# MoE half: row scaling moved from the expert input to the output gate, with the late-tile and per-expert schedules on the ScalarE, VectorE and SP queues reordered to match

A Trainium2 kernel in raw Bass, reviewed for correctness before it was run.

## The reference

~~~python
import numpy as np
import jax
import jax.numpy as jnp
def _softmax(x, axis=-1):
    return jax.nn.softmax(x, axis=axis)
def _gelu(x):
    return jax.nn.gelu(x, approximate=True)
def _silu(x):
    return jax.nn.silu(x)
def _sigmoid(x):
    return jax.nn.sigmoid(x)
def _layernorm(x, axis=-1, eps=1e-05):
    m = jnp.mean(x, axis=axis, keepdims=True)
    v = jnp.var(x, axis=axis, keepdims=True)
    return (x - m) / jnp.sqrt(v + eps)
def _scatter_add(tgt, idx, src, axis=0):
    return tgt.at[idx].add(src)
def _segment_sum(src, seg, n):
    return jax.ops.segment_sum(src, seg, n)
kernel_name = 'mk_metaformer_d1_conv_nhwc1024_r4_0f139f'
def setup_inputs(seed: int=0):
    np.random.seed(seed)
    _w = jnp.asarray
    def _rec_inputs():
        import jax
        import jax.numpy as jnp
        _gk = jax.random.key(seed)
        x = -0.000125 + 0.9999 * jax.random.normal(jax.random.fold_in(_gk, 1), (8, 16, 16, 256), jnp.float32)
        return x
    x = _rec_inputs()
    def _L0_conv_setup():
        import jax, jax.numpy as jnp
        import numpy as np
        B, H, W, D = (8, 16, 16, 256)
        def _dist(n, dtype):
            i = jnp.arange(n)
            return jnp.square(i[:, None] - i[None, :]).astype(dtype)
        key = jax.random.key(seed)
        ks = jax.random.split(key, 10)
        s = 0.02
        return {'x': jax.random.normal(ks[0], (B, H, W, D), dtype=jnp.float32), 'Wq': jax.random.normal(ks[1], (D, D), dtype=jnp.float32) * s, 'bq': jnp.zeros((D,), dtype=jnp.float32), 'Wk': jax.random.normal(ks[2], (D, D), dtype=jnp.float32) * s, 'bk': jnp.zeros((D,), dtype=jnp.float32), 'Wv': jax.random.normal(ks[3], (D, D), dtype=jnp.float32) * s, 'bv': jnp.zeros((D,), dtype=jnp.float32), 'Wo': jax.random.normal(ks[4], (D, D), dtype=jnp.float32) * s, 'bo': jnp.zeros((D,), dtype=jnp.float32), 'sigma': jnp.ones((1,), dtype=jnp.float32)}
    _L0_conv_all = _L0_conv_setup()
    _L0_conv_in = {k: v for k, v in _L0_conv_all.items() if k in ('Wq', 'bq', 'Wk', 'bk', 'Wv', 'bv', 'Wo', 'bo', 'sigma')}
    del _L0_conv_all
    def _L0_ffn_setup():
        import jax, jax.numpy as jnp
        import numpy as np
        CAPACITY_FACTOR = 1.0
        def _top1_gate(x2d, wg):
            S, _ = x2d.shape
            E = wg.shape[1]
            C = int(CAPACITY_FACTOR * S / E)
            logits = x2d @ wg
            gates = jax.nn.softmax(logits, axis=-1)
            idx = jnp.argmax(gates, axis=-1)
            mask = jax.nn.one_hot(idx, E, dtype=jnp.int32)
            loc = jnp.cumsum(mask, axis=0) - 1
            me = jnp.mean(gates, axis=0)
            ce = jnp.mean(mask.astype(gates.dtype), axis=0)
            l_aux = E * jnp.sum(me * ce)
            mask = mask * (loc < C).astype(jnp.int32)
            gate_s = jnp.sum(gates * mask, axis=-1)
            loc_s = jnp.sum(loc * mask, axis=-1)
            loc_oh = jax.nn.one_hot(loc_s, C, dtype=gates.dtype)
            combine = (gate_s[:, None] * mask.astype(gates.dtype))[:, :, None] * loc_oh[:, None, :]
            dispatch = (combine > 0).astype(gates.dtype)
            return (l_aux, combine, dispatch)
        key = jax.random.key(seed)
        k1, k2, k3, k4 = jax.random.split(key, 4)
        s, b, m, E, ffn = (512, 4, 256, 8, 1024)
        x = jax.random.normal(k1, (s, b, m), dtype=jnp.float32)
        wg = jax.random.normal(k2, (m, E), dtype=jnp.float32) * 0.02
        w1 = jax.random.normal(k3, (E, m, ffn), dtype=jnp.float32) * 0.02
        w2 = jax.random.normal(k4, (E, ffn, m), dtype=jnp.float32) * 0.02
        return {'x': x, 'wg': wg, 'w1': w1, 'w2': w2}
    _L0_ffn_all = _L0_ffn_setup()
    _L0_ffn_in = {k: v for k, v in _L0_ffn_all.items() if k in ('wg', 'w1', 'w2')}
    del _L0_ffn_all
    return {'x': x, 'L0_conv_Wq': _L0_conv_in['Wq'], 'L0_conv_bq': _L0_conv_in['bq'], 'L0_conv_Wk': _L0_conv_in['Wk'], 'L0_conv_bk': _L0_conv_in['bk'], 'L0_conv_Wv': _L0_conv_in['Wv'], 'L0_conv_bv': _L0_conv_in['bv'], 'L0_conv_Wo': _L0_conv_in['Wo'], 'L0_conv_bo': _L0_conv_in['bo'], 'L0_conv_sigma': _L0_conv_in['sigma'], 'L0_ffn_wg': _L0_ffn_in['wg'], 'L0_ffn_w1': _L0_ffn_in['w1'], 'L0_ffn_w2': _L0_ffn_in['w2']}
def reference(x, L0_conv_Wq, L0_conv_bq, L0_conv_Wk, L0_conv_bk, L0_conv_Wv, L0_conv_bv, L0_conv_Wo, L0_conv_bo, L0_conv_sigma, L0_ffn_wg, L0_ffn_w1, L0_ffn_w2):
    import jax
    import jax.numpy as jnp
    def _L0_conv_ref(x, Wq, bq, Wk, bk, Wv, bv, Wo, bo, sigma):
        import jax, jax.numpy as jnp
        import numpy as np
        B, H, W, D = (8, 16, 16, 256)
        def _dist(n, dtype):
            i = jnp.arange(n)
            return jnp.square(i[:, None] - i[None, :]).astype(dtype)
        b, h, w, d = x.shape
        gw = 1.0 / (2.0 * jnp.square(sigma))
        q = jnp.einsum('bhwd,ed->bhwe', x, Wq) + bq
        k = jnp.einsum('bhwd,ed->bhwe', x, Wk) + bk
        v = jnp.einsum('bhwd,ed->bhwe', x, Wv) + bv
        r_qk = jnp.einsum('bhwd,bhkd->bhwk', q, k) - gw[0] * _dist(w, x.dtype)
        r_attn = jax.nn.softmax(r_qk, axis=-1)
        r_out = jnp.einsum('bhwk,bhkd->bhwd', r_attn, v)
        c_qk = jnp.einsum('bhwd,bgwd->bwhg', q, k) - gw[0] * _dist(h, x.dtype)
        c_attn = jax.nn.softmax(c_qk, axis=-1)
        c_out = jnp.einsum('bwhg,bgwd->bhwd', c_attn, v)
        out = r_out + c_out
        return jnp.einsum('bhwd,ed->bhwe', out, Wo) + bo
    def _L0_ffn_ref(x, wg, w1, w2):
        import jax, jax.numpy as jnp
        import numpy as np
        CAPACITY_FACTOR = 1.0
        def _top1_gate(x2d, wg):
            S, _ = x2d.shape
            E = wg.shape[1]
            C = int(CAPACITY_FACTOR * S / E)
            logits = x2d @ wg
            gates = jax.nn.softmax(logits, axis=-1)
            idx = jnp.argmax(gates, axis=-1)
            mask = jax.nn.one_hot(idx, E, dtype=jnp.int32)
            loc = jnp.cumsum(mask, axis=0) - 1
            me = jnp.mean(gates, axis=0)
            ce = jnp.mean(mask.astype(gates.dtype), axis=0)
            l_aux = E * jnp.sum(me * ce)
            mask = mask * (loc < C).astype(jnp.int32)
            gate_s = jnp.sum(gates * mask, axis=-1)
            loc_s = jnp.sum(loc * mask, axis=-1)
            loc_oh = jax.nn.one_hot(loc_s, C, dtype=gates.dtype)
            combine = (gate_s[:, None] * mask.astype(gates.dtype))[:, :, None] * loc_oh[:, None, :]
            dispatch = (combine > 0).astype(gates.dtype)
            return (l_aux, combine, dispatch)
        s, b, m = x.shape
        x2d = x.reshape(-1, m)
        l_aux, combine, dispatch = _top1_gate(x2d, wg)
        combine = combine[:, None]
        dispatch = dispatch[:, None]
        xr = x2d[:, None, :]
        dispatched = jnp.einsum('szfc,szm->zfcm', dispatch, xr)
        E = w1.shape[0]
        di = dispatched.reshape(E, -1, m)
        h = jax.nn.relu(jnp.einsum('ecm,emh->ech', di, w1))
        eo = jnp.einsum('ech,ehm->ecm', h, w2)
        eo = eo[None]
        out = jnp.einsum('szfc,zfcm->sm', combine, eo)
        return out.reshape(s, b, m)
    def _gn(v, G=32, eps=1e-05):
        B_, H_, W_, C_ = v.shape
        g = v.reshape(B_, H_, W_, G, C_ // G)
        m = jnp.mean(g, axis=(1, 2, 4), keepdims=True)
        s = jnp.var(g, axis=(1, 2, 4), keepdims=True)
        return ((g - m) / jnp.sqrt(s + eps)).reshape(v.shape)
    def _ln_c(v, eps=1e-06):
        m = jnp.mean(v, axis=-1, keepdims=True)
        s = jnp.var(v, axis=-1, keepdims=True)
        return (v - m) / jnp.sqrt(s + eps)
    def _ln_t(v, eps=1e-05):
        m = jnp.mean(v, axis=-1, keepdims=True)
        s = jnp.var(v, axis=-1, keepdims=True)
        return (v - m) / jnp.sqrt(s + eps)
    def _to_tokens(v):
        B_, H_, W_, C_ = v.shape
        return v.reshape(B_, H_ * W_, C_)
    def _from_tokens(t, like):
        return t.reshape(like.shape)
    x = x + _L0_conv_ref(_ln_c(x), L0_conv_Wq, L0_conv_bq, L0_conv_Wk, L0_conv_bk, L0_conv_Wv, L0_conv_bv, L0_conv_Wo, L0_conv_bo, L0_conv_sigma)
    t = _to_tokens(x)
    t = t + _L0_ffn_ref(_ln_t(t), L0_ffn_wg, L0_ffn_w1, L0_ffn_w2)
    x = _from_tokens(t, x)
    return x
_drawn_inputs = setup_inputs
def setup_inputs(seed=0):
    import zlib
    import numpy as np
    out = dict(_drawn_inputs(seed))
    spreads = {'L0_conv_bq': (0.0, 0.295),
     'L0_conv_bk': (0.0, 0.8),
     'L0_conv_bv': (0.0, 0.1),
     'L0_conv_bo': (0.0, 0.1)}
    factors = {}
    for name, (base, spread) in spreads.items():
        noise = np.random.default_rng([zlib.crc32(name.encode()), seed]).standard_normal(out[name].shape)
        drawn = base * np.exp(spread * noise) if base else spread * noise
        out[name] = jnp.asarray(drawn.astype(out[name].dtype))
    for name, factor in factors.items():
        out[name] = (out[name] * factor).astype(out[name].dtype)
    return out
~~~

## The kernel before

This version passed the check below.

Parts that the change does not touch are left out, as marked.

~~~python
import numpy as np
from contextlib import ExitStack
import concourse.bass as bass
from concourse import mybir
B, HH, WW, D = 8, 16, 16, 256
TB = HH * WW
N = B * TB
P = 128
DC = D // P
NT = N // P
E, F = 8, 1024
CAP = N // E
FC = F // P
EPS_C, EPS_T = 1e-6, 1e-5
EXTRA = E + 2
COL_LOGIT, COL_MEAN, COL_TOK = D, D + E, D + E + 1
VW = D + EXTRA
RW = E * VW
MW = VW + E
NOWHERE = 2 * N
X_GROUPS = ((0, 2), (2, 4), (4, 6), (6, 8), (8, 12), (12, NT))
WARM_UP, WARM_TAIL = 10, 6
EARLY = B - 2
W1_TURNS = (3, 4, 5, 6)
OFF = 1e30
def shape_constants():
# ... lines 27 to 34 left out
    rank = np.tile(E - np.arange(E), (P, 2))
# ... lines 36 to 43 left out
TABLE_W = 3 * P + 3 * TB + 2 * E
# ... lines 45 to 51 left out
class Chain:
    def __init__(self, eng, sem):
        self.eng, self.sem, self.n = eng, sem, 0
    def mark(self, instruction):
        instruction.then_inc(self.sem, 1)
        self.n += 1
    def done(self, instruction=None):
        if instruction is not None:
            self.mark(instruction)
        self.eng.wait_ge(self.sem, self.n)
def build(nc, x, Wq, bq, Wk, bk, Wv, bv, Wo, bo, sigma, wg, w1, w2, tables_in, eye, tokens, slots, out):
    f32, f32r, bf16, i32, u32 = mybir.dt.float32, mybir.dt.float32r, mybir.dt.bfloat16, mybir.dt.int32, mybir.dt.uint32
    ALU, ACT, AX = mybir.AluOpType, mybir.ActivationFunctionType, mybir.AxisListType
    ctx = ExitStack()
    with ctx:
        def sb(name, shape, dt=f32):
            return ctx.enter_context(nc.sbuf_tensor(name, shape, dt))
        def bank(name):
            return ctx.enter_context(nc.psum_tensor(name, [P, 512], f32))
        def sem(name):
            return ctx.enter_context(nc.semaphore(name))
# ... lines 73 to 119 left out
        lmax, rmax = sb("lmax", [P, 2]), sb("rmax", [P, 2])
        ranked = sb("ranked", [P, 2, E])
        chosen = sb("chosen", [P, 2, E], bf16)
        both = sb("both", [P, E], bf16)
        before = [sb(f"before{j}", [P, E], bf16) for j in range(2)]
        counted, loc = sb("counted", [P, 2, E]), sb("loc", [P, 2])
        place_of = [sb(f"place_of{j}", [P, 2]) for j in range(2)]
        slot = [sb(f"slot{j}", [P, 2], i32) for j in range(2)]
        empty = sb("empty", [P, VW])
        ss_t, var_t, rstd_t, nmr_t = (sb(n, [P, 3, 2]) for n in ("ss_t", "var_t", "rstd_t", "nmr_t"))
        ss_g, var_g, rstd_g, nmr_g, gsum, gate_g = (sb(n, [P, NT]) for n in ("ss_g", "var_g", "rstd_g", "nmr_g", "gsum", "gate_g"))
        lmax_g, shift_g = [sb(f"lmax_g{j}", [P, 2]) for j in range(2)], [sb(f"shift_g{j}", [P, 2, E]) for j in range(2)]
        exp_g = [sb(f"exp_g{j}", [P, 2, E]) for j in range(2)]
        xs = [sb(f"xs{j}", [P, 2, D]) for j in range(2)]
        xg_high, xg_low = ([sb(f"xg_{n}{j}", [P, DC, CAP], f32r) for j in range(2)] for n in ("high", "low"))
        w1_high, w1_low = ([sb(f"w1_{n}{j}", [P, DC, F], f32r) for j in range(2)] for n in ("high", "low"))
        w2_high, w2_low = ([sb(f"w2_{n}{j}", [P, FC, D], f32r) for j in range(2)] for n in ("high", "low"))
        h_high, h_low = ([sb(f"h_{n}{j}", [P, FC, CAP], f32r) for j in range(2)] for n in ("high", "low"))
        y = [sb(f"y{j}", [P, 2, D]) for j in range(2)]
        goal = [sb(f"goal{j}", [P, 2], i32) for j in range(2)]
# ... lines 140 to 142 left out
        def two_banks(name):
            return ctx.enter_context(nc.psum_tensor(name, [P, 2, 512], f32))
# ... lines 145 to 185 left out
        q_made, q_high_ready, q_ready = sem("q_made"), sem("q_high_ready"), sem("q_ready")
        s_made, top_ready = sem("s_made"), sem("top_ready")
        v_made, v_ready, pre_ready = sem("v_made"), sem("v_ready"), sem("pre_ready")
        e_ready, u_ready = sem("e_ready"), sem("u_ready")
        pT_made, pT_ready = sem("pT_made"), sem("pT_ready")
        o_made, x2_ready = sem("o_made"), sem("x2_ready")
        before_ready = sem("before_ready")
        chosen_ready, count_made, count_read, slot_ready = (sem(n) for n in ("chosen_ready", "count_made", "count_read", "slot_ready"))
        token_ready = sem("token_ready")
        ss_t_ready, var_t_ready, rstd_t_ready, nmr_t_ready = (sem(n) for n in ("ss_t_ready", "var_t_ready", "rstd_t_ready", "nmr_t_ready"))
        xn2_ready, onehot_ready, xs0_ready, x0_made = sem("xn2_ready"), sem("onehot_ready"), sem("xs0_ready"), sem("x0_made")
        early_in, place_in = sem("early_in"), sem("place_in")
        ss_g_ready, var_g_ready, rstd_g_ready, nmr_g_ready, shift_g_ready, gsum_ready = (sem(n) for n in (
            "ss_g_ready", "var_g_ready", "rstd_g_ready", "nmr_g_ready", "shift_g_ready", "gsum_ready"))
        attn_step, route_step, gate_step, pre_step = sem("attn_step"), sem("route_step"), sem("gate_step"), sem("pre_step")
        xs_ready, gT_made, gT_ready = sem("xs_ready"), sem("gT_made"), sem("gT_ready")
        xg_split, h_made, h_high_ready, h_split = sem("xg_split"), sem("h_made"), sem("h_high_ready"), sem("h_split")
        y_made, y_ready = sem("y_made"), [sem(f"y_ready{j}") for j in range(2)]
        goal_ready = sem("goal_ready")
        pool_passed, dve_passed = sem("pool_passed"), sem("dve_passed")
        block = ctx.enter_context(nc.Block())
        x_view = x.rearrange("b h w d -> (b h w) d").rearrange("(t p) d -> p t d", p=P)
        out_rows = out.rearrange("b h w d -> (b h w) d")
# ... lines 209 to 213 left out
        def matrix(w):
            return w.rearrange("(c p) d -> p c d", p=P)
        def tiles(i):
            return slice(2 * i, 2 * i + 2)
        def x_group(i):
# ... lines 219 to 227 left out
        def w1_high_count(e):
            return (DC * e if e < 2 else DC * e + 4 - DC)
        def slots_landed(e):
            return (slots_in[1 - e], 16) if e < 2 else (slots_in[2], 16 * (E - 2))
        def w1_piece(n):
            return n // 2, slice((n % 2) * (F // 2), (n % 2 + 1) * (F // 2))
        @block.sync
        def _(sp):
# ... lines 236 to 250 left out
            for g in range(3, len(X_GROUPS)):
                load_x(g)
            sp.dma_start(token[:, :], tokens[:, 0:NT]).then_inc(token_in, 16)
            sp.sem_inc(row_free, 4)
            sp.wait_ge(xT_made, 1)
            sp.wait_ge(empty_ready, 1)
            for e in range(E):
                sp.dma_start(slots_view[:, e, :, :], empty[:, None, :].to_broadcast([P, 2, VW])).then_inc(slots_empty, 16)
            sp.wait_ge(m_ready, 1)
            sp.dma_start(w2_in_sb[:, :, :], w2_view[0]).then_inc(w2_in, 16)
            sp.wait_ge(w1_split, 1)
            sp.dma_start(w1_in_sb[:, :, :], w1_view[1]).then_inc(w1_in, 16)
            sp.wait_ge(b_ready, 1)
            sp.dma_start(place_row, tokens[:, NT:NT + CAP]).then_inc(place_in, 16)
            def store_x2(i):
                j, k = i % 2, i // 2
                sp.wait_ge(x2_ready, 2 * i + 2)
                sp.dma_start(out_view[:, tiles(i), :], row[j][:, :, 0:D]).then_inc(x2_stored[j], 16)
                sp.wait_ge(x2_stored[j], 16 * (k + 1))
                sp.sem_inc(row_free, 1)
                sp.wait_ge(row_sent[j], 32 * (k + 1))
                sp.sem_inc(row_free, 1)
            for i in range(EARLY):
                store_x2(i)
            sp.dma_start(sl_early, slots_view[:, 0, :, :]).then_inc(early_in, 16)
            sp.wait_ge(x2_ready, 2 * (B - 1))
            sp.dma_start(out_view[:, tiles(B - 2), :], row[0][:, :, 0:D]).then_inc(x2_stored[0], 16)
            sp.wait_ge(early_in, 16)
            sp.wait_ge(w1_split, 2)
# ... lines 280 to 282 left out
            def load_slots(e, group):
                sp.dma_start(sl[:, tiles(e), :], slots_view[:, e, :, :]).then_inc(slots_in[group], 16)
            load_slots(1, 0)
            sp.wait_ge(xs0_ready, 1)
            load_slots(0, 1)
            for e in range(2, E):
                load_slots(e, 2)
            sp.wait_ge(w2_split, 1)
            sp.wait_ge(first_w2_low, 1)
            sp.dma_start(w2_in_sb[:, :, :], w2_view[1]).then_inc(w2_in, 16)
            sp.sem_inc(y_free, 2)
            for e in range(2, E):
                sp.wait_ge(w2_split, e)
                sp.dma_start(w2_in_sb[:, :, :], w2_view[e]).then_inc(w2_in, 16)
                if e < E - 1:
                    sp.wait_ge(w1_split, e + 1)
                    sp.dma_start(w1_in_sb[:, :, :], w1_view[e + 1]).then_inc(w1_in, 16)
                sp.wait_ge(y_sent[e % 2], 32 * (e // 2))
                sp.sem_inc(y_free, 1)
            for j in range(2):
                sp.wait_ge(y_sent[j], 32 * (E // 2))
        @block.gpsimd
        def _(pool):
            nc.gpsimd.memset(empty[:, :], 0.0).then_inc(token_ready, 1)
            pool.wait_ge(token_ready, 1)
            nc.gpsimd.memset(empty[:, COL_TOK:COL_TOK + 1], float(NOWHERE)).then_inc(empty_ready, 1)
            nc.gpsimd.dma_start(sigma_sb[:, :], sigma[None, :].to_broadcast([P, 1])).then_inc(rows_in, 16)
            nc.gpsimd.dma_start(bo_sb[:, :], bo[None, :].to_broadcast([P, D])).then_inc(rows_in, 16)
            def first_rstd(g):
                a, b = X_GROUPS[g]
                pool.wait_ge(var_ready, g + 1)
                nc.gpsimd.tensor_tensor(rstd[:, a:b], var_eps[:, a:b], minus_half[:, a:b], ALU.pow).then_inc(rstd_ready, 1)
                pool.wait_ge(rstd_ready, g + 1)
                nc.gpsimd.tensor_tensor(nmr[:, a:b], minus_mean[:, a:b], rstd[:, a:b], ALU.mult).then_inc(nmr_ready, 1)
                nc.gpsimd.tensor_tensor(std[:, a:b], var_eps[:, a:b], rstd[:, a:b], ALU.mult).then_inc(std_ready, 1)
            for g in range(2):
                first_rstd(g)
            pool.wait_ge(ones_ready, 1)
            pool.wait_ge(small_in, 32)
            bv_cols_wide, bo_cols_wide = (b[:, :].unsqueeze(2).to_broadcast([P, DC, P]) for b in (bv_sb, bo_cols))
            nc.gpsimd.tensor_tensor(bv_wide[:, :, :], bv_cols_wide, bv_cols_wide, ALU.add)
            nc.gpsimd.tensor_tensor(bo_wide[:, :, :], bo_cols_wide, ones_wide[:, :].unsqueeze(1).to_broadcast([P, DC, P]),
                                    ALU.mult).then_inc(wide_ready, 1)
            first_rstd(2)
            first_rstd(3)
            pool.wait_ge(w1_high_ready, DC)
            nc.gpsimd.tensor_tensor(w1_low[0][:, :, :], w1_in_sb[:, :, :], w1_high[0][:, :, :].bitcast(f32), ALU.subtract).then_inc(w1_split, 1)
            first_rstd(4)
            pre = Chain(pool, pre_step)
            def pre_residual(i):
                j = i % 2
                own = xb[j][:, :, COL_LOGIT:COL_LOGIT + E]
                pool.wait_ge(v_ready, i + 1)
                pool.wait_ge(std_ready, x_group(i) + 1)
                wait(pool, x2_ready, 2 * (i - 1))
                pre.mark(nc.gpsimd.tensor_tensor(own, v_sb[j][:, :, VW:MW], std[:, tiles(i)].unsqueeze(2).to_broadcast([P, 2, E]), ALU.mult))
                nc.gpsimd.tensor_tensor(xb[j][:, :, COL_MEAN], minus_mean[:, tiles(i)], ow[:, E:E + 1].to_broadcast([P, 2]), ALU.add)
                nc.gpsimd.tensor_copy(xb[j][:, :, COL_TOK], token[:, tiles(i)])
                pre.done()
                nc.gpsimd.tensor_tensor(own, own, ow[:, None, 0:E].to_broadcast([P, 2, E]), ALU.add).then_inc(pre_ready, 1)
            def x_and_bias(i):
                pool.wait_ge(xT_high_ready, min(i + 2, B))
                wait(pool, x2_ready, 2 * (i - 1))
                nc.gpsimd.tensor_tensor(xb[i % 2][:, :, 0:D], x_sb[:, tiles(i), :],
                                        obias[:, None, :].to_broadcast([P, 2, D]), ALU.add).then_inc(xb_ready, 1)
            def scatter_rows(i):
                wait_apart(pool, slot_ready, i + 1, pool_passed)
                for t in range(2):
                    nc.gpsimd.indirect_dma_start(
                        slot_rows, bass.IndirectOffsetOnAxis(ap=slot_of(i)[:, t:t + 1].bitcast(u32), axis=0),
                        row_of(i)[:, t, :], None, bounds_check=E * N - 1, oob_is_err=False).then_inc(
                            row_sent_last if i == B - 1 else row_sent[i % 2], 16)
            def second_w1_low(n):
                c, part = w1_piece(n)
                pool.wait_ge(w1_high_ready, DC + n + 1)
                step = nc.gpsimd.tensor_tensor(w1_low[1][:, c, part], w1_in_sb[:, c, part], w1_high[1][:, c, part].bitcast(f32), ALU.subtract)
                if n == 3:
                    step.then_inc(w1_split, 1)
            pool.wait_ge(b_ready, 1)
            x_and_bias(0)
            pool.wait_ge(token_in, 16)
            pre_residual(0)
            x_and_bias(1)
            first_rstd(5)
            pool.wait_ge(slots_empty, 16 * E)
            for i in range(2, B):
                pre_residual(i - 1)
                x_and_bias(i)
                if i in W1_TURNS:
                    second_w1_low(i - W1_TURNS[0])
                scatter_rows(i - 2)
            pre_residual(B - 1)
            def late_rstd(n, rows):
                pool.wait_ge(ss_t_ready, n + 1)
                nc.gpsimd.tensor_scalar(var_t[:, n, :], ss_t[:, n, :], 1.0 / D, EPS_T, ALU.mult, ALU.add).then_inc(var_t_ready, 1)
                pool.wait_ge(var_t_ready, n + 1)
                nc.gpsimd.tensor_tensor(rstd_t[:, n, :], var_t[:, n, :], minus_half[:, 0:2], ALU.pow).then_inc(rstd_t_ready, 1)
                pool.wait_ge(rstd_t_ready, n + 1)
                nc.gpsimd.tensor_tensor(nmr_t[:, n, :], rows[:, :, COL_MEAN], rstd_t[:, n, :], ALU.mult).then_inc(nmr_t_ready, 1)
            late_rstd(0, row[0])
            late_rstd(1, row_last)
            late_rstd(2, sl_early)
            scatter_rows(B - 2)
            scatter_rows(B - 1)
            def split_w2(e, parts):
                for part in parts:
                    pool.wait_ge(w2_high_ready, 2 * e + part + 1)
                    half = slice(part * FC // 2, (part + 1) * FC // 2)
                    step = nc.gpsimd.tensor_tensor(w2_low[e % 2][:, half, :], w2_in_sb[:, half, :], w2_high[e % 2][:, half, :].bitcast(f32), ALU.subtract)
                step.then_inc(w2_split, 1)
            def slot_rstd(e, turn):
                own = tiles(e)
                pool.wait_ge(ss_g_ready, turn)
                nc.gpsimd.tensor_scalar(var_g[:, own], ss_g[:, own], 1.0 / D, EPS_T, ALU.mult, ALU.add).then_inc(var_g_ready, 1)
                pool.wait_ge(var_g_ready, turn)
                nc.gpsimd.tensor_tensor(rstd_g[:, own], var_g[:, own], minus_half[:, 0:2], ALU.pow).then_inc(rstd_g_ready, 1)
                pool.wait_ge(rstd_g_ready, turn)
                nc.gpsimd.tensor_tensor(nmr_g[:, own], sl[:, own, COL_MEAN], rstd_g[:, own], ALU.mult).then_inc(nmr_g_ready, 1)
            def scatter_y(e):
                j = e % 2
                pool.wait_ge(goal_ready, e + 1)
                for c in range(2):
                    if e == E - 1 or c == 0:
                        wait_apart(pool, y_ready[j], e // 2 + 1 + c, pool_passed)
                    nc.gpsimd.indirect_dma_start(
                        out_rows, bass.IndirectOffsetOnAxis(ap=goal[j][:, c:c + 1].bitcast(u32), axis=0),
                        y[j][:, c, :], None, bounds_check=N - 1, oob_is_err=False).then_inc(y_sent[j], 16)
            split_w2(0, [0])
            slot_rstd(1, 1)
            slot_rstd(0, 2)
            slot_rstd(2, 3)
            for j in range(2):
                pool.wait_ge(x2_stored[j], 16 * (B // 2 - j))
            pool.wait_ge(x2_stored_last, 16)
            scatter_y(0)
            split_w2(1, range(2))
# ... lines 419 to 426 left out
        def _(pe):
            def product(out_ap, lhs, rhs, columns, rows):
                for c in range(DC):
                    step = nc.tensor.matmul(out_ap, lhs[:, c, columns], rhs[:, c, rows], start=c == 0, stop=c == DC - 1)
                return step
            def three_passes(out_ap, stationary, moving, last="moving", before_last=None, before_pair=None):
                n = len(stationary)
                for c in range(n):
# ... lines 435 to 456 left out
            def query(i):
# ... lines 458 to 460 left out
                for d in range(DC):
                    step = three_passes(ps_q[:, d, :], [(a_high[:, c, chunk[d]], a_low[:, c, chunk[d]]) for c in range(DC)],
                                        [(xT_high[j][:, c, :], xT_low[j][:, c, :]) for c in range(DC)],
                                        before_last=(lambda: pe.wait_ge(xT_ready, i + 1)) if d == 0 else None)
                step.then_inc(q_made, 1)
            def scores(i):
# ... lines 467 to 469 left out
                for t in range(2):
                    three_passes(scores_of(i, t), [(qT_high[:, c, chunk[t]], qT_low[:, c, chunk[t]]) for c in range(DC)],
                                 [(xT_high[j][:, c, :], xT_low[j][:, c, :]) for c in range(DC)], last="stationary",
                                 before_last=(lambda: pe.wait_ge(q_ready, i + 1)) if t == 0 else None).then_inc(s_made, 1)
            def values(i):
                j = i % 2
# ... lines 476 to 648 left out
        def _(act):
# ... lines 650 to 674 left out
            def transposed_prob_tile(i, t):
                wait(act, o_made, 2 * i)
                act.wait_ge(pT_made, 2 * i + t + 1)
                own = slice(t * P, (t + 1) * P)
                nc.scalar.activation(pT[:, :, own], pT_of(i, t)[:, :, own], ACT.Copy).then_inc(pT_ready, 1)
            def exponentials(i):
                j = i % 2
                wait(act, pT_made, 2 * i)
                for t in range(2):
                    act.wait_ge(top_ready, 4 * i + 2 * t + 2)
                    nc.scalar.activation(e_col[:, t, :], s_col[:, t, :], ACT.Exp, bias=ntop[:, t, 0:1], scale=-1.0, accum_out=esum[j][:, t:t + 1])
                    nc.scalar.activation(e_row[:, t, :], s_row[:, t, :], ACT.Exp, bias=ntop[:, t, 1:2], scale=-1.0,
                                         accum_out=esum[j][:, 2 + t:3 + t]).then_inc(e_ready, 1)
            def values(i):
                act.wait_ge(v_made, i + 1)
                wait(act, pre_ready, i - 1)
                nc.scalar.activation(v_sb[i % 2][:, :, :], ps_v[:, :, 0:MW], ACT.Copy).then_inc(v_ready, 1)
            def second_w1_high(n):
                c, part = w1_piece(n)
                act.wait_ge(w1_in, 32)
                nc.scalar.activation(w1_high[1][:, c, part], w1_in_sb[:, c, part], ACT.Copy).then_inc(w1_high_ready, 1)
            def split_w(high, loaded, raw, ready, e, which=range(2)):
                act.wait_ge(loaded, 16 * (e + 1))
                parts = raw.shape[1] // 2
                for part in which:
                    half = slice(part * parts, (part + 1) * parts)
                    nc.scalar.activation(high[e % 2][:, half, :], raw[:, half, :], ACT.Copy).then_inc(ready, 1)
            def split_w1(e, **which):
                split_w(w1_high, w1_in, w1_in_sb, w1_high_ready, e, **which)
            def split_w2(e, **which):
                split_w(w2_high, w2_in, w2_in_sb, w2_high_ready, e, **which)
            act.wait_ge(fold_a, 1)
            nc.scalar.activation(a_high[:, :, :], ps_q, ACT.Copy, scale=-1.0).then_inc(a_high_ready, 1)
            transposed_x(0)
            act.wait_ge(fold_wo, 1)
# ... lines 710 to 732 left out
                if i == B - 2:
                    split_w2(0, which=[0])
                values(i)
            split_w2(0, which=[1])
            transposed_prob(B - 2)
            exponentials(B - 1)
            values(B - 1)
            for t in range(2):
                transposed_prob_tile(B - 1, t)
            def squares(n, rows, target, t):
                step = nc.scalar.activation(target[:, t, :], rows[:, t, 0:D], ACT.Square, bias=rows[:, t, COL_MEAN:COL_MEAN + 1],
                                            accum_out=ss_t[:, n, t:t + 1])
                if t == 1:
                    step.then_inc(ss_t_ready, 1)
            def late_rows(n, rows, target, t):
                return nc.scalar.activation(target[:, t, :], rows[:, t, 0:D], ACT.Identity, scale=rstd_t[:, n, t:t + 1], bias=nmr_t[:, n, t:t + 1])
            act.wait_ge(xT_made, B)
            for t in range(2):
                act.wait_ge(x2_ready, 2 * (B - 2) + t + 1)
                squares(0, row[0], xn, t)
            for t in range(2):
                act.wait_ge(x2_ready, 2 * (B - 1) + t + 1)
                squares(1, row_last, s_col, t)
            act.dma_start(out_view[:, tiles(B - 1), :], row_last[:, :, 0:D]).then_inc(x2_stored_last, 16)
            act.wait_ge(nmr_t_ready, 1)
            for t in range(2):
                late_rows(0, row[0], xn, t).then_inc(xn2_ready, 1)
            act.wait_ge(early_in, 16)
            for t in range(2):
                squares(2, sl_early, xs[0], t)
            act.wait_ge(nmr_t_ready, 2)
            for t in range(2):
                late_rows(1, row_last, s_col, t).then_inc(xn2_ready, 1)
            act.wait_ge(nmr_t_ready, 3)
            for t in range(2):
                step = late_rows(2, sl_early, xs[0], t)
            step.then_inc(xs0_ready, 1)
            for c in range(DC):
                act.wait_ge(x0_made, c + 1)
                step = nc.scalar.activation(xg_high[0][:, c, :], ps_x0[c], ACT.Copy)
            step.then_inc(gT_ready, 1)
            def slot_squares(e, turn):
                act.wait_ge(*slots_landed(e))
                wait(act, ss_g_ready, turn - 2)
                for t in range(2):
                    r = 2 * e + t
                    step = nc.scalar.activation(square_g[turn % 2][t], sl[:, r, 0:D], ACT.Square, bias=sl[:, r, COL_MEAN:COL_MEAN + 1], accum_out=ss_g[:, r:r + 1])
                step.then_inc(ss_g_ready, 1)
            def slot_exps(e, turn):
                act.wait_ge(shift_g_ready, turn)
                act.wait_ge(rstd_g_ready, turn)
                wait(act, gsum_ready, turn - 2)
                for t in range(2):
                    r = 2 * e + t
                    step = nc.scalar.activation(exp_g[turn % 2][:, t, :], shift_g[e % 2][:, t, :], ACT.Exp, scale=rstd_g[:, r:r + 1], accum_out=gsum[:, r:r + 1])
                step.then_inc(gsum_ready, 1)
            def gathered_T(e):
                act.wait_ge(gT_made, e)
                nc.scalar.activation(xg_high[e % 2][:, :, :], ps_gT[e % 2], ACT.Copy).then_inc(gT_ready, 1)
            def hidden(e, part):
                for q in part:
                    act.wait_ge(h_made, (FC // 2) * e + q + 1)
                    nc.scalar.activation(h_high[e % 2][:, 2 * q:2 * q + 2, :], ps_h[q], ACT.Relu).then_inc(h_high_ready, 1)
            hidden(0, range(4))
            slot_squares(1, 1)
            split_w1(2, which=[0])
            slot_squares(0, 2)
            slot_exps(1, 1)
            gathered_T(1)
            slot_exps(0, 2)
            split_w1(2, which=[1])
            slot_squares(2, 3)
            hidden(1, [0, 1])
            split_w2(1)
            hidden(1, [2, 3])
            gathered_T(2)
            slot_squares(3, 4)
            for e in range(1, E - 1):
                if e + 1 < E:
                    slot_exps(e + 1, e + 2)
                hidden(e + 1, [0, 1])
                split_w2(e + 1)
                hidden(e + 1, [2, 3])
                if e + 2 < E:
                    gathered_T(e + 2)
                    split_w1(e + 2)
# ... lines 819 to 821 left out
        def _(dve):
# ... lines 823 to 829 left out
            def first_norm(g):
# ... lines 831 to 838 left out
                nc.vector.tensor_scalar(minus_mean[:, a:b], mean_var[:, a:b, 0], -1.0, None, ALU.mult)
                nc.vector.tensor_scalar(var_eps[:, a:b], mean_var[:, a:b, 1], EPS_C, None, ALU.add).then_inc(var_ready, 1)
            def low_part(low, exact, high):
                return nc.vector.tensor_tensor(low, exact, high.bitcast(f32), ALU.subtract)
# ... lines 843 to 867 left out
            dve.wait_ge(a_high_ready, 1)
            nc.vector.scalar_tensor_tensor(a_low[:, :, :], ps_q, -1.0, a_high[:, :, :].bitcast(f32), ALU.mult, ALU.subtract).then_inc(a_ready, 1)
            x_low(0)
            dve.wait_ge(qbias_made, 1)
            nc.vector.tensor_scalar(qbias[:, :], ps_qbias, -1.0, None, ALU.mult).then_inc(qbias_ready, 1)
            dve.wait_ge(wo_wgc_made, 1)
            nc.vector.tensor_copy(woT[:, :, D:VW], ps_wo_wgc).then_inc(wo_wgc_ready, 1)
# ... lines 875 to 880 left out
            def bias_rows():
                dve.wait_ge(obias_made, 1)
                setup.mark(nc.vector.tensor_copy(ow[:, :], ps_ow))
                nc.vector.tensor_tensor(obias[:, :], ps_obias, bo_sb[:, :], ALU.add).then_inc(b_ready, 1)
            def maxima(i, t):
                wait_apart(dve, s_made, 2 * i + (t + 1 if i == B - 1 else 2), dve_passed)
                nc.vector.tensor_tensor_reduce(
                    out=s_col[:, t, :], in0=scores_of(i, t), in1=mask_col[:, t * TB:(t + 1) * TB], scale=1.0,
                    scalar=3e38, op0=ALU.add, op1=ALU.min, accum_out=ntop[:, t, 0:1]).then_inc(top_ready, 1)
                nc.vector.tensor_tensor_reduce(
                    out=s_row[:, t, :], in0=scores_of(i, t)[:, t * P:(t + 1) * P], in1=mask_row[:, :], scale=1.0,
                    scalar=3e38, op0=ALU.add, op1=ALU.min, accum_out=ntop[:, t, 1:2]).then_inc(top_ready, 1)
            attn = Chain(dve, attn_step)
            def weights(i, t):
# ... lines 895 to 902 left out
            def residual(i, t):
# ... lines 904 to 910 left out
                nc.vector.scalar_tensor_tensor(row_of(i)[:, t, :], ps_o[:, t, 0:VW], einv[j][:, t:t + 1], xb[j][:, t, :],
                                               ALU.mult, ALU.add).then_inc(x2_ready, 1)
            route = Chain(dve, route_step)
            def choose(i):
# ... lines 915 to 921 left out
                nc.vector.tensor_tensor(chosen[:, :, :], rank, wide(rmax[:, :]), ALU.is_equal).then_inc(chosen_ready, 1)
            def place(i, target):
                j = i % 2
                dve.wait_ge(chosen_ready, i + 1)
                route.mark(nc.vector.tensor_tensor(both[:, :], chosen[:, 0, :], chosen[:, 1, :], ALU.add))
                dve.wait_ge(count_made, i + 1)
                nc.vector.tensor_tensor(counted[:, :, :], ps_count_late if i >= EARLY else ps_count, chosen[:, :, :], ALU.mult).then_inc(count_read, 1)
                route.done()
                if i < B - 1:
                    nc.vector.tensor_tensor(before[1 - j][:, :], before[j][:, :], both[:, :], ALU.add).then_inc(before_ready, 1)
                dve.wait_ge(count_read, i + 1)
                route.done(nc.vector.tensor_reduce(loc[:, :], counted[:, :, :], axis=AX.X, op=ALU.add))
                return nc.vector.scalar_tensor_tensor(target[:, :], loc[:, :], float(E), rmax[:, :], ALU.mult, ALU.subtract)
            def turn(i):
                x_low(i + 1)
                maxima(i, 0)
# ... lines 938 to 960 left out
            def onehots(n):
                for t in range(2):
                    nc.vector.tensor_scalar(onehot[n][:, t, :], place_row, place_of[n][:, t:t + 1], None, ALU.is_equal).then_inc(onehot_ready, 1)
            maxima(B - 1, 0)
            place(B - 3, slot_of(B - 3)).then_inc(slot_ready, 1)
# ... lines 966 to 984 left out
                dve.wait_ge(w2_high_ready, 2)
                part = slice(n * FC // 4, (n + 1) * FC // 4)
                return nc.vector.tensor_tensor(w2_low[0][:, part, :], w2_in_sb[:, part, :], w2_high[0][:, part, :].bitcast(f32), ALU.subtract)
            def slot_shift(e):
                dve.wait_ge(*slots_landed(e))
                logits = sl[:, tiles(e), COL_LOGIT:COL_LOGIT + E]
                gate.done(nc.vector.tensor_reduce(lmax_g[e % 2][:, :], logits, axis=AX.X, op=ALU.max))
                nc.vector.tensor_tensor(shift_g[e % 2][:, :, :], logits, wide(lmax_g[e % 2][:, :]), ALU.subtract).then_inc(shift_g_ready, 1)
            gate = Chain(dve, gate_step)
            def gathered(e, turn):
                dve.wait_ge(nmr_g_ready, turn)
                for t in range(2):
                    r = 2 * e + t
                    step = nc.vector.tensor_scalar(xs[e % 2][:, t, :], sl[:, r, 0:D], rstd_g[:, r:r + 1], nmr_g[:, r:r + 1], ALU.mult, ALU.add)
                step.then_inc(xs_ready, 1)
            def gathered_low(e):
                dve.wait_ge(gT_ready, e + 1)
                nc.vector.tensor_tensor(xg_low[e % 2][:, :, :], ps_gT[e % 2], xg_high[e % 2][:, :, :].bitcast(f32), ALU.subtract).then_inc(xg_split, 1)
            def split_w1(e, which=range(DC)):
                for c in which:
                    dve.wait_ge(w1_high_ready, w1_high_count(e) + c + 1)
                    step = nc.vector.tensor_tensor(w1_low[e % 2][:, c, :], w1_in_sb[:, c, :], w1_high[e % 2][:, c, :].bitcast(f32), ALU.subtract)
                if c == DC - 1:
                    step.then_inc(w1_split, 1)
            def hidden_low(e, part=range(FC // 2)):
                j = e % 2
                for q in part:
                    dve.wait_ge(h_high_ready, (FC // 2) * e + q + 1)
                    nc.vector.scalar_tensor_tensor(h_low[j][:, 2 * q:2 * q + 2, :], ps_h[q], 0.0,
                                                   h_high[j][:, 2 * q:2 * q + 2, :].bitcast(f32), ALU.max, ALU.subtract).then_inc(h_split, 1)
            def output_rows(e, turn):
                j, last = e % 2, e == E - 1
                dve.wait_ge(gsum_ready, turn)
                gate.done(nc.vector.reciprocal(gate_g[:, tiles(e)], gsum[:, tiles(e)]))
                dve.wait_ge(y_free, e + 1)
                nc.vector.tensor_copy(goal[j][:, :], sl[:, tiles(e), COL_TOK]).then_inc(goal_ready, 1)
                for t in range(2):
                    if last or t == 0:
                        dve.wait_ge(y_made, e + 1 + t)
                    r = 2 * e + t
                    step = nc.vector.scalar_tensor_tensor(y[j][:, t, :], ps_y_last[t] if last else ps_y[j][:, t, :], gate_g[:, r:r + 1],
                                                          sl[:, r, 0:D], ALU.mult, ALU.add)
                    if last or t == 1:
                        step.then_inc(y_ready[j], 1)
            first_w2_piece(2)
            for c in range(DC):
                dve.wait_ge(gT_ready, 1)
                step = nc.vector.tensor_tensor(xg_low[0][:, c, :], ps_x0[c], xg_high[0][:, c, :].bitcast(f32), ALU.subtract)
            step.then_inc(xg_split, 1)
            hidden_low(0, [0])
            first_w2_piece(3).then_inc(first_w2_low, 1)
            hidden_low(0, [1, 2, 3])
            slot_shift(1)
            slot_shift(0)
            gathered(1, 1)
            split_w1(2, which=[0])
            gathered_low(1)
            split_w1(2, which=[1])
            output_rows(0, 2)
            gathered(2, 3)
            hidden_low(1)
            gathered_low(2)
            for e in range(1, E - 1):
                slot_shift(e + 1)
                if e + 2 < E:
                    gathered(e + 2, e + 3)
                    hidden_low(e + 1)
                    gathered_low(e + 2)
                    split_w1(e + 2)
                else:
                    hidden_low(e + 1)
                output_rows(e, 1 if e == 1 else e + 1)
            output_rows(E - 1, E)
_INS = ["x", "L0_conv_Wq", "L0_conv_bq", "L0_conv_Wk", "L0_conv_bk", "L0_conv_Wv", "L0_conv_bv", "L0_conv_Wo",
        "L0_conv_bo", "L0_conv_sigma", "L0_ffn_wg", "L0_ffn_w1", "L0_ffn_w2"]
def kernel(**inputs):
# ... lines 1061 to 1065 left out
    for name, a in [(n, inputs[n]) for n in _INS] + [("tables", table), ("eye", ident), ("tokens", token)]:
        a = np.ascontiguousarray(a)
        arrays[f"in_{name}"] = a
        args.append(nc.dram_tensor(f"in_{name}", a.shape, mybir.dt.from_np(a.dtype), kind="ExternalInput").ap())
    slots = nc.dram_tensor("slots", [N, RW], mybir.dt.float32, kind="Internal").ap()
    out = nc.dram_tensor("out_0", [B, HH, WW, D], mybir.dt.float32, kind="ExternalOutput").ap()
# ... lines 1072 to 1075 left out
~~~

## The change

Relu and the two expert products commute with a positive row scale, so expert inputs only need centring and 1/std can be folded into the gate. This removes the `ss_t`/`var_t`/`rstd_t`/`nmr_t` chain and `nmr_g` from the critical path. `gathered` can then start as soon as the slot rows land. The ScalarE, VectorE and SP sequences are rearranged so that transposes, weight splits and the next W1 load begin sooner.

~~~diff
--- before.py
+++ after.py
@@ -125,10 +125,9 @@
         counted, loc = sb("counted", [P, 2, E]), sb("loc", [P, 2])
         place_of = [sb(f"place_of{j}", [P, 2]) for j in range(2)]
         slot = [sb(f"slot{j}", [P, 2], i32) for j in range(2)]
         empty = sb("empty", [P, VW])
-        ss_t, var_t, rstd_t, nmr_t = (sb(n, [P, 3, 2]) for n in ("ss_t", "var_t", "rstd_t", "nmr_t"))
-        ss_g, var_g, rstd_g, nmr_g, gsum, gate_g = (sb(n, [P, NT]) for n in ("ss_g", "var_g", "rstd_g", "nmr_g", "gsum", "gate_g"))
+        ss_g, var_g, rstd_g, gsum, ginv, gate_g = (sb(n, [P, NT]) for n in ("ss_g", "var_g", "rstd_g", "gsum", "ginv", "gate_g"))
         lmax_g, shift_g = [sb(f"lmax_g{j}", [P, 2]) for j in range(2)], [sb(f"shift_g{j}", [P, 2, E]) for j in range(2)]
         exp_g = [sb(f"exp_g{j}", [P, 2, E]) for j in range(2)]
         xs = [sb(f"xs{j}", [P, 2, D]) for j in range(2)]
         xg_high, xg_low = ([sb(f"xg_{n}{j}", [P, DC, CAP], f32r) for j in range(2)] for n in ("high", "low"))
@@ -191,13 +190,12 @@
         o_made, x2_ready = sem("o_made"), sem("x2_ready")
         before_ready = sem("before_ready")
         chosen_ready, count_made, count_read, slot_ready = (sem(n) for n in ("chosen_ready", "count_made", "count_read", "slot_ready"))
         token_ready = sem("token_ready")
-        ss_t_ready, var_t_ready, rstd_t_ready, nmr_t_ready = (sem(n) for n in ("ss_t_ready", "var_t_ready", "rstd_t_ready", "nmr_t_ready"))
         xn2_ready, onehot_ready, xs0_ready, x0_made = sem("xn2_ready"), sem("onehot_ready"), sem("xs0_ready"), sem("x0_made")
         early_in, place_in = sem("early_in"), sem("place_in")
-        ss_g_ready, var_g_ready, rstd_g_ready, nmr_g_ready, shift_g_ready, gsum_ready = (sem(n) for n in (
-            "ss_g_ready", "var_g_ready", "rstd_g_ready", "nmr_g_ready", "shift_g_ready", "gsum_ready"))
+        ss_g_ready, var_g_ready, rstd_g_ready, shift_g_ready, gsum_ready = (sem(n) for n in (
+            "ss_g_ready", "var_g_ready", "rstd_g_ready", "shift_g_ready", "gsum_ready"))
         attn_step, route_step, gate_step, pre_step = sem("attn_step"), sem("route_step"), sem("gate_step"), sem("pre_step")
         xs_ready, gT_made, gT_ready = sem("xs_ready"), sem("gT_made"), sem("gT_ready")
         xg_split, h_made, h_high_ready, h_split = sem("xg_split"), sem("h_made"), sem("h_high_ready"), sem("h_split")
         y_made, y_ready = sem("y_made"), [sem(f"y_ready{j}") for j in range(2)]
@@ -291,13 +289,13 @@
             sp.wait_ge(first_w2_low, 1)
             sp.dma_start(w2_in_sb[:, :, :], w2_view[1]).then_inc(w2_in, 16)
             sp.sem_inc(y_free, 2)
             for e in range(2, E):
-                sp.wait_ge(w2_split, e)
-                sp.dma_start(w2_in_sb[:, :, :], w2_view[e]).then_inc(w2_in, 16)
                 if e < E - 1:
                     sp.wait_ge(w1_split, e + 1)
                     sp.dma_start(w1_in_sb[:, :, :], w1_view[e + 1]).then_inc(w1_in, 16)
+                sp.wait_ge(w2_split, e)
+                sp.dma_start(w2_in_sb[:, :, :], w2_view[e]).then_inc(w2_in, 16)
                 sp.wait_ge(y_sent[e % 2], 32 * (e // 2))
                 sp.sem_inc(y_free, 1)
             for j in range(2):
                 sp.wait_ge(y_sent[j], 32 * (E // 2))
@@ -371,18 +369,8 @@
                 if i in W1_TURNS:
                     second_w1_low(i - W1_TURNS[0])
                 scatter_rows(i - 2)
             pre_residual(B - 1)
-            def late_rstd(n, rows):
-                pool.wait_ge(ss_t_ready, n + 1)
-                nc.gpsimd.tensor_scalar(var_t[:, n, :], ss_t[:, n, :], 1.0 / D, EPS_T, ALU.mult, ALU.add).then_inc(var_t_ready, 1)
-                pool.wait_ge(var_t_ready, n + 1)
-                nc.gpsimd.tensor_tensor(rstd_t[:, n, :], var_t[:, n, :], minus_half[:, 0:2], ALU.pow).then_inc(rstd_t_ready, 1)
-                pool.wait_ge(rstd_t_ready, n + 1)
-                nc.gpsimd.tensor_tensor(nmr_t[:, n, :], rows[:, :, COL_MEAN], rstd_t[:, n, :], ALU.mult).then_inc(nmr_t_ready, 1)
-            late_rstd(0, row[0])
-            late_rstd(1, row_last)
-            late_rstd(2, sl_early)
             scatter_rows(B - 2)
             scatter_rows(B - 1)
             def split_w2(e, parts):
                 for part in parts:
@@ -395,10 +383,8 @@
                 pool.wait_ge(ss_g_ready, turn)
                 nc.gpsimd.tensor_scalar(var_g[:, own], ss_g[:, own], 1.0 / D, EPS_T, ALU.mult, ALU.add).then_inc(var_g_ready, 1)
                 pool.wait_ge(var_g_ready, turn)
                 nc.gpsimd.tensor_tensor(rstd_g[:, own], var_g[:, own], minus_half[:, 0:2], ALU.pow).then_inc(rstd_g_ready, 1)
-                pool.wait_ge(rstd_g_ready, turn)
-                nc.gpsimd.tensor_tensor(nmr_g[:, own], sl[:, own, COL_MEAN], rstd_g[:, own], ALU.mult).then_inc(nmr_g_ready, 1)
             def scatter_y(e):
                 j = e % 2
                 pool.wait_ge(goal_ready, e + 1)
                 for c in range(2):
@@ -738,35 +724,21 @@
             exponentials(B - 1)
             values(B - 1)
             for t in range(2):
                 transposed_prob_tile(B - 1, t)
-            def squares(n, rows, target, t):
-                step = nc.scalar.activation(target[:, t, :], rows[:, t, 0:D], ACT.Square, bias=rows[:, t, COL_MEAN:COL_MEAN + 1],
-                                            accum_out=ss_t[:, n, t:t + 1])
-                if t == 1:
-                    step.then_inc(ss_t_ready, 1)
-            def late_rows(n, rows, target, t):
-                return nc.scalar.activation(target[:, t, :], rows[:, t, 0:D], ACT.Identity, scale=rstd_t[:, n, t:t + 1], bias=nmr_t[:, n, t:t + 1])
+            def centred(rows, target, t):
+                return nc.scalar.activation(target[:, t, :], rows[:, t, 0:D], ACT.Identity, bias=rows[:, t, COL_MEAN:COL_MEAN + 1])
             act.wait_ge(xT_made, B)
             for t in range(2):
                 act.wait_ge(x2_ready, 2 * (B - 2) + t + 1)
-                squares(0, row[0], xn, t)
+                centred(row[0], xn, t).then_inc(xn2_ready, 1)
             for t in range(2):
                 act.wait_ge(x2_ready, 2 * (B - 1) + t + 1)
-                squares(1, row_last, s_col, t)
+                centred(row_last, s_col, t).then_inc(xn2_ready, 1)
             act.dma_start(out_view[:, tiles(B - 1), :], row_last[:, :, 0:D]).then_inc(x2_stored_last, 16)
-            act.wait_ge(nmr_t_ready, 1)
-            for t in range(2):
-                late_rows(0, row[0], xn, t).then_inc(xn2_ready, 1)
             act.wait_ge(early_in, 16)
             for t in range(2):
-                squares(2, sl_early, xs[0], t)
-            act.wait_ge(nmr_t_ready, 2)
-            for t in range(2):
-                late_rows(1, row_last, s_col, t).then_inc(xn2_ready, 1)
-            act.wait_ge(nmr_t_ready, 3)
-            for t in range(2):
-                step = late_rows(2, sl_early, xs[0], t)
+                step = centred(sl_early, xs[0], t)
             step.then_inc(xs0_ready, 1)
             for c in range(DC):
                 act.wait_ge(x0_made, c + 1)
                 step = nc.scalar.activation(xg_high[0][:, c, :], ps_x0[c], ACT.Copy)
@@ -793,20 +765,21 @@
                 for q in part:
                     act.wait_ge(h_made, (FC // 2) * e + q + 1)
                     nc.scalar.activation(h_high[e % 2][:, 2 * q:2 * q + 2, :], ps_h[q], ACT.Relu).then_inc(h_high_ready, 1)
             hidden(0, range(4))
+            split_w1(2, which=[0])
             slot_squares(1, 1)
-            split_w1(2, which=[0])
+            gathered_T(1)
             slot_squares(0, 2)
+            split_w1(2, which=[1])
             slot_exps(1, 1)
-            gathered_T(1)
             slot_exps(0, 2)
-            split_w1(2, which=[1])
             slot_squares(2, 3)
             hidden(1, [0, 1])
-            split_w2(1)
+            split_w2(1, which=[0])
             hidden(1, [2, 3])
             gathered_T(2)
+            split_w2(1, which=[1])
             slot_squares(3, 4)
             for e in range(1, E - 1):
                 if e + 1 < E:
                     slot_exps(e + 1, e + 2)
@@ -990,13 +963,13 @@
                 logits = sl[:, tiles(e), COL_LOGIT:COL_LOGIT + E]
                 gate.done(nc.vector.tensor_reduce(lmax_g[e % 2][:, :], logits, axis=AX.X, op=ALU.max))
                 nc.vector.tensor_tensor(shift_g[e % 2][:, :, :], logits, wide(lmax_g[e % 2][:, :]), ALU.subtract).then_inc(shift_g_ready, 1)
             gate = Chain(dve, gate_step)
-            def gathered(e, turn):
-                dve.wait_ge(nmr_g_ready, turn)
+            def gathered(e):
+                dve.wait_ge(*slots_landed(e))
                 for t in range(2):
                     r = 2 * e + t
-                    step = nc.vector.tensor_scalar(xs[e % 2][:, t, :], sl[:, r, 0:D], rstd_g[:, r:r + 1], nmr_g[:, r:r + 1], ALU.mult, ALU.add)
+                    step = nc.vector.tensor_scalar(xs[e % 2][:, t, :], sl[:, r, 0:D], sl[:, r, COL_MEAN:COL_MEAN + 1], None, ALU.add)
                 step.then_inc(xs_ready, 1)
             def gathered_low(e):
                 dve.wait_ge(gT_ready, e + 1)
                 nc.vector.tensor_tensor(xg_low[e % 2][:, :, :], ps_gT[e % 2], xg_high[e % 2][:, :, :].bitcast(f32), ALU.subtract).then_inc(xg_split, 1)
@@ -1014,9 +987,10 @@
                                                    h_high[j][:, 2 * q:2 * q + 2, :].bitcast(f32), ALU.max, ALU.subtract).then_inc(h_split, 1)
             def output_rows(e, turn):
                 j, last = e % 2, e == E - 1
                 dve.wait_ge(gsum_ready, turn)
-                gate.done(nc.vector.reciprocal(gate_g[:, tiles(e)], gsum[:, tiles(e)]))
+                gate.done(nc.vector.reciprocal(ginv[:, tiles(e)], gsum[:, tiles(e)]))
+                gate.done(nc.vector.tensor_tensor(gate_g[:, tiles(e)], ginv[:, tiles(e)], rstd_g[:, tiles(e)], ALU.mult))
                 dve.wait_ge(y_free, e + 1)
                 nc.vector.tensor_copy(goal[j][:, :], sl[:, tiles(e), COL_TOK]).then_inc(goal_ready, 1)
                 for t in range(2):
                     if last or t == 0:
@@ -1033,22 +1007,22 @@
             step.then_inc(xg_split, 1)
             hidden_low(0, [0])
             first_w2_piece(3).then_inc(first_w2_low, 1)
             hidden_low(0, [1, 2, 3])
+            gathered(1)
+            split_w1(2, which=[0])
             slot_shift(1)
             slot_shift(0)
-            gathered(1, 1)
-            split_w1(2, which=[0])
             gathered_low(1)
+            gathered(2)
             split_w1(2, which=[1])
             output_rows(0, 2)
-            gathered(2, 3)
             hidden_low(1)
             gathered_low(2)
             for e in range(1, E - 1):
                 slot_shift(e + 1)
                 if e + 2 < E:
-                    gathered(e + 2, e + 3)
+                    gathered(e + 2)
                     hidden_low(e + 1)
                     gathered_low(e + 2)
                     split_w1(e + 2)
                 else:
~~~

## The check

The check is the build for the chip, then a run in the instruction-level simulator with its race detector on. The run must end, and the outputs must be finite and agree with the reference within bounds. The ways it can end:

A. it passes
B. a data race: two accesses to the same memory (SBUF, PSUM or DRAM) that nothing orders, a PSUM bank conflict among them
C. a semaphore race: a wait that different increments can meet, or an increment or clear that is not ordered with a wait and can change what the wait sees
D. deadlock or hang: instructions wait on each other for ever, whether the build finds the cycle, the simulator stops, or the run times out
E. NaN or inf turns up in an output or on the way
F. wrong values: finite, but they differ from the reference by more than the check allows
G. a read of memory that was never written or still holds another tile's data, or an access out of bounds
H. the build refuses the kernel: no space, an operand or instruction that the hardware rules do not allow, or a check of the builder such as low-precision accumulation
I. the chip stops the program with an error

## The review, before the run

**Algebra.** `COL_MEAN` holds the negated mean, so `centred` and the new `gathered` give x − mean. Since rstd > 0, relu(rstd·z) = rstd·relu(z), and `gate_g = ginv * rstd_g` restores the scale. An empty slot has zero data, rstd ≈ 316 and gsum = 8, so its gate is about 40 against a product of 0. That is finite, and its token is `NOWHERE`. The high/low splits are relative, so their precision is unchanged.

**rstd_g into VectorE.** `output_rows` waits `gsum_ready` for its turn, and `slot_exps` waited `rstd_g_ready` for the same turn. Both new gate steps go through `gate.done`. Safe.

**xs reuse.**
- `gathered(2)` overwrites `xs[0]`. VectorE has already waited `gT_ready` 1, which follows `x0_made` and so PE's last read of `xs[0]`.
- `gathered(3)` overwrites `xs[1]` after `gathered_low(1)` waited `gT_ready` 2.
- The landing of `sl` is now waited for directly through `slots_landed`.

**Earlier xs_ready.** `gathered(1)` still follows `hidden_low(0, [1, 2, 3])`, so ScalarE's expert-0 PSUM reads precede it. `output_rows(0, 2)` still precedes `gathered_low(2)`, hence h(2) and any rewrite of `ps_y[0]`.

**Counts.**
- `w1_high_ready` is 6 before expert 2, and VectorE asks for 7 and 8.
- `w2_high_ready` keeps its order when expert 1's split is divided.
- `xn2_ready` still reaches 4 in the same order.
- `shift_g` is rewritten only after `gsum_ready` 2.

**Deadlock.** On SP, `w1_split` e+1 never depends on the w2(e) load that now follows it. For e = 3, `w1_split` 4 needs w1(3) and w2(2), both issued in trip 2. On ScalarE, `gathered_T(2)` now precedes `split_w2(1, which=[1])`. This hangs only if PE runs out(1) before the transposes of expert 2. PE's order is hidden, but the steady-state sequence suggests the opposite.

**DRAM `slots`: least trusted.** SP issues `sp.dma_start(sl_early, slots_view[:, 0, :, :])` after `store_x2` for i = 0..5. That covers the scatters of tile pairs 0..5 through `row_sent`. The read must still finish before pairs 6 and 7 are scattered, because those write more rows of the same tensor, expert 0's included.

Before the change, Pool ran `late_rstd(2, sl_early)` ahead of `scatter_rows(B - 2)`. Its `pool.wait_ge(ss_t_ready, 3)` could pass only after ScalarE's `squares(2, sl_early, ...)`, which followed `act.wait_ge(early_in, 16)`. The arithmetic chain was therefore also the fence between the read and the last scatters.

Now Pool goes from `pre_residual(B - 1)` straight into `scatter_rows(B - 2)`, whose only gate is `slot_ready` ≥ 7. That count comes from VectorE's placement of pair 6, built on `chosen_ready` and `count_made`. No visible part of that path waits for `early_in`.

The remaining `early_in` waits are on ScalarE and SP, and neither visibly signals Pool. SP's wait guards only SP's later loads. The scatter is issued from Pool and the read from SP, and the Trainium skill's page "DMA: Bandwidth & Descriptors" says only a completion semaphore orders two DMAs.

The addresses do meet. Expert 0 expects about 256 of 2048 tokens, so pairs 6 and 7 supply roughly 64. Their places run from about 192 upward, mostly below `CAP` = 256 and so inside the range being read. If the read caught such a row, the one-hot product would add it a second time.

A hidden VectorE wait on `early_in` before the last two `slot_ready` increments would close this. Pool would be the natural place for such a wait, and it has none.

**Other fences lost with late_rstd.** `split_w2(0, [0])` on Pool may run earlier. It writes `w2_low[0]` from `w2_in_sb` after `w2_high_ready` 1, and both are separately guarded. `scatter_y(0)` still waits for every x2 store.

Chances: A 22, B 67, C 2, D 4, E 1, F 2, G 1, H 1, I 0.

Forecast: B

## The result

The version failed with a data race.

~~~text
RaceCondition: Single-core race (core 0)
WRITE(slots) without proper synchronization with prior op READ(slots) that updates early_in to 16, but this WRITE only waited on early_in >= 0. Both are SDMA packets (numbered per (queue, engine) ring, over the whole run, in the order their producers registered them): prior is packets on HWDGE queue of SP (qSPDynamicHW) engines 0,1,2,3,4,5,6,7,8,9,10,11,12,13,14,15 (#32 on engine 0); current is packet #14 on SWDGE queue 0 (qPoolDynamic) engine 1: different DMA queues, and nothing but a waited semaphore orders packets across queues. Remedy: wait the earlier DMA's semaphore before issuing the la [cut]
Prior Instruction I-120 :  SP DMACopy out=[dt.float32@sl_set:[[4256, 128], [266, 2], [1, 266]]] in=[dt.float32@slots_set:[[2128, 128], [272384, 2], [1, 266]]] queue=qSPDynamicHW mode=Copy oob_is_err=True cce_op=AluOpType.bypass single_packet=False ant_dge_precooked=True  update:S[early_in]+=16
Current Instruction I-367 :  PL DMACopy out=[dt.float32@slots_set:[[266, 16384], [1, 266]]] in=[dt.float32@row0_set:[[532, 128], [1, 266]], dt.uint32@slot0_set:[[2, 128], [1, 1]], R[Pool_val_16383_365]] queue=qPoolDynamic mode=Copy oob_is_err=False cce_op=AluOpType.bypass single_packet=False ant_dge_precooked=False  update:S[row_sent0]+=16
~~~

## The repair

A later version passed the same check. Against the failing version:

~~~diff
--- before.py
+++ after.py
@@ -364,18 +364,19 @@
             first_rstd(5)
             pool.wait_ge(slots_empty, 16 * E)
             for i in range(2, B):
                 pre_residual(i - 1)
                 x_and_bias(i)
                 if i in W1_TURNS:
                     second_w1_low(i - W1_TURNS[0])
                 scatter_rows(i - 2)
             pre_residual(B - 1)
+            pool.wait_ge(early_in, 16)
             scatter_rows(B - 2)
             scatter_rows(B - 1)
             def split_w2(e, parts):
                 for part in parts:
                     pool.wait_ge(w2_high_ready, 2 * e + part + 1)
                     half = slice(part * FC // 2, (part + 1) * FC // 2)
                     step = nc.gpsimd.tensor_tensor(w2_low[e % 2][:, half, :], w2_in_sb[:, half, :], w2_high[e % 2][:, half, :].bitcast(f32), ALU.subtract)
                 step.then_inc(w2_split, 1)
             def slot_rstd(e, turn):
~~~

## Why

**The two accesses.** The tool names a read and a write of the DRAM tensor `slots`. The read is SP's `sp.dma_start(sl_early, slots_view[:, 0, :, :]).then_inc(early_in, 16)`: instruction I-120, which updates `early_in` to 16. The write is a Pool indirect DMA, I-367. It takes its data from `row0` and its indices from `slot0`, and it increments `row_sent0`.

**Which scatter it is.** `row_sent[0]` belongs to the even pairs: 0, 2, 4 and 6. SP runs `store_x2` for i = 0..5 before the early read. For the even pairs this includes `sp.wait_ge(row_sent[j], 32 * (k + 1))` up to 96, so pairs 0, 2 and 4 have landed before the read is issued. Pair 6 remains, from `scatter_rows(B - 2)`.

**The fence that was removed.**
1. Before the change, Pool ran `late_rstd(2, sl_early)` ahead of `scatter_rows(B - 2)`.
2. That call waited for `ss_t_ready` 3.
3. `squares` raised `ss_t_ready` once for each of n = 0, 1 and 2. The third increment came from `squares(2, sl_early, xs[0], t)`.
4. ScalarE reached that call only after `act.wait_ge(early_in, 16)`.

The scatter of pair 6 therefore could not be issued before the early read had completed.

The change moves the row scale into the gate and deletes `late_rstd` together with `ss_t_ready`. Pool now goes from `pre_residual(B - 1)` directly to `scatter_rows(B - 2)`, which waits for `slot_ready` 7. ScalarE and SP still wait for `early_in`, but neither passes that on to Pool before the scatter. The tool says the same: the write "only waited on early_in >= 0".

The read is on SP's hardware queue and the write on Pool's software queue. Issue order across two queues orders nothing. Had some other semaphore path led from `early_in` to `slot_ready` 7, the tool should not have complained.

**The repair.** Its only added line is `pool.wait_ge(early_in, 16)` before `scatter_rows(B - 2)`. In the printed code `early_in` is raised by one DMA only, and 16 is its full count, so the wait means that the whole read has landed. Pool executes in order, so the line also holds back `scatter_rows(B - 1)`, which had lost the same fence.

The wait cannot block itself. The early read needs the scatters of pairs 0..5, and Pool issues the last of them in trip i = 7 of its loop, ahead of the wait.

This is a cure: the missing order is now in the program. The repaired version keeps the gate algebra, the moved W1 loads and the new ScalarE and VectorE sequences unchanged, and it passed. None of those caused the failure.

**What is not settled.** The tool prints the scatter's destination as all 16384 rows of 266 values. It does not show whether it resolved the real indices, so it is not shown that an index of pair 6 fell on a row being read in this run. An overlap is possible by layout. The early read covers places 0 to 255 of expert 0, and a token of pair 6 chosen for expert 0 within capacity goes to one of those places. Whether the failing version would also give wrong values was not run.

## On a chip

The hazard is real on a chip: the Trainium skill's page "DMA: Bandwidth & Descriptors" says that nothing orders DMAs across the engines and that a completion semaphore is the ordering available. A late read could pick up a row of pair 6 or 7, and the one-hot path for those two pairs would then probably count it again; that consequence is inferred from the code. How often the timing would allow it was not run.

## The review in hindsight

The review was right, and named the cause as the tool later did. The deciding step was to treat the deleted statistics chain as a synchronisation path: "The arithmetic chain was therefore also the fence between the read and the last scatters." It followed `ss_t_ready` 3 back to `act.wait_ge(early_in, 16)`, then asked what Pool still waited for. It found only `slot_ready` ≥ 7, and it named Pool as the place for the missing wait, where the repair put it.

It kept open a VectorE wait on `early_in` that might order the scatter indirectly, and the tool's "early_in >= 0" closes that. The statement "The addresses do meet" rests on an expected count of about 256 tokens for expert 0, not on the actual routing. It supports the chance of harm, but the tool's message does not show whether the report depended on the real addresses.

## What to carry to other kernels

When a change deletes a computation, list every semaphore wait that goes with it and ask which memory accesses those waits ordered besides the deleted values. Here the removed `late_rstd` waits also kept a DRAM read ahead of later scatters into the same tensor. For a DMA that rewrites DRAM which a DMA on another queue reads, find the wait on the reader's completion semaphore, or a chain leading from it, on the engine that issues the write. A wait for the same semaphore on other engines does not protect that write unless they signal onward.
